# A change to a kernel

A Trainium2 kernel in Tile. Each change is traced through the code before it is run; then its result is given, and at the end why.

## The inputs

From the reference program:

~~~python
kernel_name = 'mk_gnn_preln_d1_gnn_r8_ca77dd'
_drawn_inputs = setup_inputs
def setup_inputs(seed: int=0):
    np.random.seed(seed)
    _w = jnp.asarray
    def _rec_inputs():
        import jax
        import jax.numpy as jnp
        _gk = jax.random.key(seed)
        x = -0.000202 + 1 * jax.random.normal(jax.random.fold_in(_gk, 1), (6250, 128), jnp.float32)
        src = jax.random.randint(jax.random.fold_in(_gk, 2), (200000,), 0, 6250, jnp.int32)
        dst = jnp.minimum((6250 * jax.random.uniform(jax.random.fold_in(_gk, 3), (200000,)) ** 2.0).astype(jnp.int32), 49999)
        _o = jnp.argsort(dst, stable=True)
        src = src[_o]
        dst = dst[_o]
        edge_attr_20 = jax.random.uniform(jax.random.fold_in(_gk, 11), (200000, 20), jnp.float32, 0.0, 1)
        edge_weight1 = jax.random.uniform(jax.random.fold_in(_gk, 13), (200000, 1), jnp.float32, 0.0, 1)
        return (x, src, dst, edge_attr_20, edge_weight1)
    x, src, dst, edge_attr_20, edge_weight1 = _rec_inputs()
    def _L0_gnn_setup():
        import jax, jax.numpy as jnp
        import numpy as np
        N_ATOMS = 6250
        N_PAIRS = 200000
        F = 128
        NF = 128
        RBF = 20
        LOG2 = float(np.log(2.0))
        def shifted_softplus(x):
            return jax.nn.softplus(x) - LOG2
        key = jax.random.key(seed)
        ks = jax.random.split(key, 12)
        inv = lambda n: 1.0 / np.sqrt(n)
        return {'atomic_embedding': jax.random.normal(ks[0], (N_ATOMS, F), jnp.float32), 'pair_indices': jax.random.randint(ks[1], (2, N_PAIRS), 0, N_ATOMS, jnp.int32), 'f_ij': jax.random.uniform(ks[2], (N_PAIRS, RBF), jnp.float32), 'f_ij_cutoff': jax.random.uniform(ks[3], (N_PAIRS, 1), jnp.float32), 'W_in': jax.random.normal(ks[4], (F, NF), jnp.float32) * inv(F), 'W_f1': jax.random.normal(ks[5], (RBF, NF), jnp.float32) * inv(RBF), 'b_f1': jnp.zeros((NF,), jnp.float32), 'W_f2': jax.random.normal(ks[6], (NF, NF), jnp.float32) * inv(NF), 'b_f2': jnp.zeros((NF,), jnp.float32), 'W_o1': jax.random.normal(ks[7], (NF, F), jnp.float32) * inv(NF), 'b_o1': jnp.zeros((F,), jnp.float32), 'W_o2': jax.random.normal(ks[8], (F, F), jnp.float32) * inv(F), 'b_o2': jnp.zeros((F,), jnp.float32)}
    _L0_gnn_all = _L0_gnn_setup()
    _L0_gnn_in = {k: v for k, v in _L0_gnn_all.items() if k in ('W_in', 'W_f1', 'b_f1', 'W_f2', 'b_f2', 'W_o1', 'b_o1', 'W_o2', 'b_o2')}
    del _L0_gnn_all
    return {'x': x, 'src': src, 'dst': dst, 'edge_attr_20': edge_attr_20, 'edge_weight1': edge_weight1, 'L0_gnn_W_in': _L0_gnn_in['W_in'], 'L0_gnn_W_f1': _L0_gnn_in['W_f1'], 'L0_gnn_b_f1': _L0_gnn_in['b_f1'], 'L0_gnn_W_f2': _L0_gnn_in['W_f2'], 'L0_gnn_b_f2': _L0_gnn_in['b_f2'], 'L0_gnn_W_o1': _L0_gnn_in['W_o1'], 'L0_gnn_b_o1': _L0_gnn_in['b_o1'], 'L0_gnn_W_o2': _L0_gnn_in['W_o2'], 'L0_gnn_b_o2': _L0_gnn_in['b_o2']}
def setup_inputs(seed=0):
    import zlib
    import numpy as np
    out = dict(_drawn_inputs(seed))
    spreads = {'L0_gnn_b_f1': (0.0, 0.1),
     'L0_gnn_b_f2': (0.0, 0.1),
     'L0_gnn_b_o1': (0.0, 0.1),
     'L0_gnn_b_o2': (0.0, 0.1)}
    factors = {}
    for name, (base, spread) in spreads.items():
        noise = np.random.default_rng([zlib.crc32(name.encode()), seed]).standard_normal(out[name].shape)
        drawn = base * np.exp(spread * noise) if base else spread * noise
        out[name] = jnp.asarray(drawn.astype(out[name].dtype))
    for name, factor in factors.items():
        out[name] = (out[name] * factor).astype(out[name].dtype)
    return out
~~~

## The kernel

This version passes the check below. Parts that the changes do not touch are left out, as marked.

~~~python
from contextlib import ExitStack
import concourse.bass as bass
import concourse.tile as tile
from concourse import mybir
from concourse._compat import with_exitstack
F32 = mybir.dt.float32
BF16 = mybir.dt.bfloat16
I32 = mybir.dt.int32
I16 = mybir.dt.int16
F16 = mybir.dt.float16
AF = mybir.ActivationFunctionType
ALU = mybir.AluOpType
AX = mybir.AxisListType
PSUM = bass.MemoryType.PSUM
# ... lines 15 to 17 left out
P = 128
SC = 1024
SEG = 512
GRP = 8
# ... lines 22 to 29 stand in the diff
PREP_GAP = 9
TAIL_AHEAD = 5
WIN = 42
NR = 3 * WIN
# ... lines 34 to 36 left out
def tile_gnn(ctx: ExitStack, tc: tile.TileContext, x, fB, cT, srcT, srcr, dstr, win_, wf1, wf2, bias, bo1c, wo1,
# ... lines 38 to 40 left out
    NP = x.shape[0]
    NB, RB, BE = fB.shape
    EP = NB * BE
    KF = 6 * RB
    K1 = KF + 3
    FE = RB * BE // P
    NSC = EP // SC
    HALF = NSC // 2
    spread = big(NSC)
    NCH = -(-n_edges // P)
    NQ = -(-NCH // 4)
# ... lines 52 to 60 left out
    CE = min(128, EP // P)
    GN = NP // GRP
# ... lines 63 to 68 stand in the diff
            scat[q + 3] += min(4, NCH - 4 * q)
    for q in mpq[1::2]:
# ... lines 71 to 73 left out
    cp = ctx.enter_context(tc.tile_pool(name="cp", bufs=1))
    dp = ctx.enter_context(tc.tile_pool(name="dp", bufs=1, space=DRAM))
    edge = ctx.enter_context(ExitStack())
    ld = edge.enter_context(tc.tile_pool(name="ld", bufs=3))
    wk = edge.enter_context(tc.tile_pool(name="wk", bufs=2))
    sp_ = edge.enter_context(tc.tile_pool(name="sp", bufs=5))
    ps = edge.enter_context(tc.tile_pool(name="ps", bufs=2, space=PSUM))
    accs = []
# ... lines 82 to 85 left out
    reld = dp.tile([NSC, SC], BF16, name="reld")
    src16 = dp.tile([NSC, SC], I16, name="src16")
    fsd = dp.tile([NB, 6, RB * BE], BF16, name="fsd")
    dropd = dp.tile([P, EP // P], BF16, name="dropd")
    con = cp.tile([P, 16], F32, name="con")
    loads = {}
    st = {}
    fst = {}
    idt = cp.tile([P, P], F32, name="idt")
    x_sb = cp.tile([P, NPT, P], F32, name="x_sb")
    win_sb = cp.tile([P, P], F32, name="win_sb")
    w1f = wk.tile([K1, P], F32, tag="a", name="w1f")
    w2 = cp.tile([P, P], F32, name="w2")
    bf = cp.tile([3, P], F32, name="bf")
    bo2b = cp.tile([P, P], F32, name="bo2b")
    bo1_sb = cp.tile([P, 1], F32, name="bo1_sb")
    nbo1 = cp.tile([P, 1], F32, name="nbo1")
    srcT_sb = cp.tile([P, EP // P], I16, name="srcT_sb")
    cT_sb = cp.tile([P, EP // P], F32, name="cT_sb")
    wo1_sb = cp.tile([P, P], F32, name="wo1_sb")
    wo2_sb = cp.tile([P, P], F32, name="wo2_sb")
    accT = cp.tile([P, NP], F32, name="accT")
# ... lines 108 to 110 left out
    onesb = cp.tile([P, P], BF16, name="onesb")
    onesf = cp.tile([P, P], F32, name="onesf")
    thr = cp.tile([P, GRP - 1], F32, name="thr")
    ge = cp.tile([P, 4 * RKQ, GRP + 1], BF16, name="ge")
    dropT = cp.tile([P, EP // P], BF16, name="dropT")
    mos = []
    for i in range(2):
        mo_ = cp.tile([P, 132], F32, name=f"mo{i}")
        mos.append(mo_)
    rowid = con[:, 0:1]
    wgt = con[:, 1:2]
    wgt2 = con[:, 2:3]
    trash = con[:, 3:4]
    half = con[:, 4:5]
    lane = con[:, 13:14]
    def zero_piece(eng, k, j, parts=1):
        v = accs[k].rearrange("(p t) f -> p (t f)", p=P).rearrange("p (r e) -> r p e", r=ZR)
        w = ACC_R // ZR // parts
        for h in range(parts):
            eng.dma_start(v[j][:, h * w:(h + 1) * w], zero[:, :w])
    def xt_load(g):
        o, T = groups[g]
# ... lines 133 to 135 left out
        o, T = groups[g]
# ... lines 137 to 146 left out
        T = groups[g][1]
# ... lines 148 to 152 left out
        o, T = groups[g]
# ... lines 154 to 165 left out
        T = groups[g][1]
# ... lines 167 to 171 left out
        T = groups[g][1]
# ... lines 173 to 176 left out
        T = groups[g][1]
# ... lines 178 to 182 left out
        T = groups[g][1]
# ... lines 184 to 187 left out
        T = groups[g][1]
# ... lines 189 to 192 left out
        T = groups[g][1]
        nc.scalar.copy(pst[g]["x3"][:, :T, 1], pst[g]["rm"][:, :T])
    def prep_x3(g):
        o, T = groups[g]
# ... lines 197 to 201 left out
        o, T = groups[g]
# ... lines 203 to 205 left out
    def fb_load(b):
        t_ = ld.tile([P, FE], F32, tag="fb", name="fb", bufs=2)
        nc.sync.dma_start(t_, fB[b].rearrange("r e -> (r e)").rearrange("(p e) -> p e", p=P))
        fst[b] = {"f": t_}
    def fb_1(b):
        f3 = wk.tile([P, 3, FE], BF16, tag="f3", name="f3", bufs=2)
# ... lines 212 to 219 left out
    def fb_4(b):
        f3 = fst[b]["f3"]
# ... lines 222 to 227 left out
    def load_sc(s):
        n = min(SC, NQ * SEG - s * SC)
        pp, hh, nh = s % HALF, s // HALF, n // SEG
# ... lines 231 to 234 left out
        sb = ld.tile([P, SC], I16, tag="sb", name="sb")
# ... lines 236 to 266 left out
    def s1_eq(q):
        if q in mpi:
            return
        sb = loads[q // 2][1]
# ... lines 271 to 281 left out
    def s2_pe_x(q):
        wn = loads[q // 2][3]
        j = q % 2
        xg = ps.tile([P, 4, P], F32, tag="A", name="xg", bufs=4)
        for c in range(4):
            nc.tensor.matmul(xg[:, c, :], st[q]["oh"][:, c * P:(c + 1) * P], wn[:, j, :], start=True, stop=True)
# ... lines 288 to 294 stand in the diff
        st[q]["W"] = W
    def s2_copy(q):
        xc = wk.tile([P, 4, P], F32, tag="xc", name="xc")
        for c in range(4):
# ... lines 299 to 305 stand in the diff
        if q in mpi:
            return
        m = st[q]["m"]
        st[q]["p"] = []
        for h in range(2):
            pp = ps.tile([P, 2, 256], F32, tag="B", name="pp", bufs=4)
# ... lines 312 to 315 left out
    def s3_copy(q, h):
        if q in mpi:
            return
        if h == 0:
            st[q]["s"] = sp_.tile([P, 4, 132], F32, tag="s", name="s")
        nc.scalar.copy(st[q]["s"][:, 2 * h:2 * h + 2, :129], st[q]["p"][h][:, :, :129])
    def s3_idx(q):
        if q in mpi:
            return
        s = st[q]["s"]
        jf = sp_.tile([P, 4], F32, tag="jf", name="jf")
        if late.get("jg") != q // 8:
            late["jg"] = q // 8
            late["jd"] = sp_.tile([P, 32], F32, tag="jd", name="jd", bufs=2)
            q8 = q // 8 * 32
            n8 = min(32, EP // P - q8)
            nc.vector.tensor_scalar(late["jd"][:, :n8], srcT_sb[:, q8:q8 + n8], trash, None, op0=ALU.subtract)
        jd = late["jd"][:, 4 * (q % 8):4 * (q % 8) + 4]
        ji = sp_.tile([P, 4], I32, tag="ji", name="ji")
        nc.vector.scalar_tensor_tensor(jf, s[:, :, 128], wgt2, jd, op0=ALU.is_lt, op1=ALU.mult)
        nc.vector.tensor_scalar(ji, jf, trash, None, op0=ALU.add)
        st[q]["ji"] = ji
    def acc_of(k):
        if k < K1_END:
            return 0
# ... lines 341 to 348 left out
    def scatter(s, ji):
        k = acc_of(sc_n[0])
        sc_n[0] += 1
        nc.gpsimd.indirect_dma_start(out=accs[k][:, :], out_offset=bass.IndirectOffsetOnAxis(ap=ji, axis=0), in_=s,
# ... lines 353 to 378 stand in the diff
        o = ps_t.rearrange("p (j c) -> p j c", c=4 * w)
        v = src.rearrange("p (j c) -> p j c", c=4 * w)
# ... lines 381 to 418 stand in the diff
        pm = wk.tile([P, 4, SLOTS], BF16, tag="pm", name="pm")
        for c in range(4):
# ... lines 421 to 446 stand in the diff
        if s == 0:
            mp[q]["ms"] = wk.tile([P, 4, PW], BF16, tag="ms", name="mst", bufs=2 * RND)
        nc.scalar.copy(mp[q]["ms"][:, s, :3 * P + 3], mp[q].pop(("q", s))[:, :3 * P + 3])
    def perm_loc(q):
        lo = wk.tile([P, 4], F32, tag="lo", name="lo", bufs=2 * RND)
        nc.vector.tensor_tensor(lo, mp[q]["ms"][:, :, 3 * P], mp[q]["ms"][:, :, 3 * P + 1], op=ALU.add)
        mp[q]["lo"] = lo
    def over_pe(q):
        h = mpi[q] % 2 * OVC
        t = ps.tile([P, 512], F32, tag="B", name="po", bufs=4)
# ... lines 457 to 463 stand in the diff
        mp[q]["po"] = t
    def over_out(q):
        h = mpi[q] % 2 * OVC
        mo = mos[mpi[q] // 2 % 2]
        nc.scalar.copy(mo[h:h + OVC, :P + 3], mp[q].pop("po")[h:h + OVC, :P + 3])
    def over_idx(q):
        mo = mos[mpi[q] // 2 % 2]
        so = sp_.tile([P, 2], F32, tag="ovs", name="ovs", bufs=2)
# ... lines 472 to 482 left out
        eq = wk.tile([P, P], F32, tag="oeq", name="oeq", bufs=1)
        nc.vector.tensor_scalar(eq, mp[q].pop("row")[:, :P], mp[q]["so"][:, 1:2], None, op0=ALU.is_equal)
        mp[q]["eq"] = eq
    def over_sum(q):
        t = ps.tile([P, 512], F32, tag="B", name="osum", bufs=4)
        nc.tensor.matmul(t[:, :132], mp[q]["eq"], mos[mpi[q] // 2 % 2][:, :132], start=True, stop=True)
        mp[q]["sum"] = t
    def over_copy(q):
        s = sp_.tile([P, 132], F32, tag="os", name="os", bufs=2)
        nc.scalar.copy(s, mp[q].pop("sum")[:, :132])
        mp[q]["os"] = s
    def over_ji(q):
        s, so = mp[q]["os"], mp[q]["so"]
        jd = sp_.tile([P, 2], F32, tag="ojd", name="ojd", bufs=2)
        nc.vector.tensor_scalar(jd[:, 0:1], so[:, 1:2], trash, None, op0=ALU.subtract)
        nc.vector.scalar_tensor_tensor(jd[:, 1:2], s[:, 131:132], wgt2, jd[:, 0:1], op0=ALU.is_lt, op1=ALU.mult)
        ji = sp_.tile([P, 1], I32, tag="oji", name="oji", bufs=2)
        nc.vector.tensor_scalar(ji, jd[:, 1:2], trash, None, op0=ALU.add)
        mp[q]["ji"] = ji
    def over_scatter(q):
# ... lines 503 to 509 stand in the diff
    def unit_pe(r, s, h):
        ts = []
        for g in range(2):
            t = ps.tile([P, 512], F32, tag="B", name="un", bufs=4)
            ts.append(t)
        qs = mpq[r * RND:(r + 1) * RND]
# ... lines 516 to 519 left out
                    nc.tensor.matmul(ts[g][:, :HN], mp[q]["ms"][v, s, k * P:(k + 1) * P],
                                     mp[q]["oh"][v, h * HN:(h + 1) * HN], start=(q == qs[0] and k == 0),
                                     stop=(q == qs[-1] and k == 2))
        un[r, s, h] = ts
    def unit_evac(r, s, h):
        for g, t in enumerate(un.pop((r, s, h))):
# ... lines 526 to 529 left out
            else:
                nc.vector.tensor_tensor(v, t[:, :HN], v, op=ALU.add)
    def s3_scatter(q):
        if q in mpi:
            return
        for c in range(nchunks(q)):
            scatter(st[q]["s"][:, c, :P], st[q]["ji"][:, c:c + 1])
# ... lines 537 to 556 stand in the diff
        for j in range(ZR * 4 // 10):
            zero_piece(nc.gpsimd, 0, j)
        fts = []
        for i in range(3):
            ft_ = cp.tile([P, SC], BF16, name=f"ft{i}")
            fts.append(ft_)
            nc.gpsimd.memset(ft_[96:P, :], 1.0)
        nc.gpsimd.iota(iot, pattern=[[1, GN]], base=0, channel_multiplier=0, allow_small_or_imprecise_dtypes=True)
        xt_load(0)
# ... lines 566 to 572 stand in the diff
        nc.sync.dma_start(w2, wf2)
# ... lines 574 to 582 stand in the diff
        nc.vector.memset(dropT, 0.0)
        nc.vector.memset(ge[:, :, 0:1], 1.0)
        nc.vector.memset(ge[:, :, GRP:], 0.0)
        nc.vector.tensor_scalar(tri, iot[:, :P], lane, None, op0=ALU.is_gt)
        nc.vector.tensor_scalar(thr, iot[:, 1:GRP], float(GN), None, op0=ALU.mult)
        def split3(dst, src, rows, c0, tag):
            p = wk.tile([rows, 3, P], BF16, tag="e", name=f"{tag}_parts")
            r = wk.tile([rows, P], F32, tag="l", name=f"{tag}_rem")
            nc.vector.tensor_copy(p[:, 0], src)
            nc.vector.tensor_tensor(r, src, p[:, 0], op=ALU.subtract)
            nc.vector.tensor_copy(p[:, 1], r)
            nc.vector.tensor_tensor(p[:, 2], r, p[:, 1], op=ALU.subtract)
            nc.vector.tensor_scalar(dst, p[:, 0], con[:rows, c0:c0 + 1], None, op0=ALU.mult)
# ... lines 596 to 616 stand in the diff
        prep_norm(0)
        prep_tp(0)
        fb_2(0)
        prep_relu(0)
# ... lines 621 to 632 stand in the diff
        nc.vector.memset(ones3, 1.0)
        b2p = cp.tile([3, P], BF16, name="b2p")
        split3(b2p, bf, 3, 10, "b2")
        b2rep = cp.tile([3, 4, P], BF16, name="b2rep")
        nc.gpsimd.tensor_copy(b2rep, b2p.unsqueeze(1).to_broadcast([3, 4, P]))
# ... lines 638 to 644 stand in the diff
        for mo_ in mos:
            nc.vector.tensor_copy(mo_[:, 131:132], wgt)
        if NQ > 2:
# ... lines 648 to 653 left out
        def at(i, point, fn, *a):
            hooks.setdefault((i, point), []).append((fn, a))
# ... lines 656 to 658 left out
        def late_cols():
            w = -(-(EP // P - CE) // 2)
# ... lines 661 to 682 stand in the diff
            at(Z3[j] if spread else 0, "L", zero_piece, nc.sync, 3, j)
        for g in range(1, NG):
            if not spread:
# ... lines 686 to 716 left out
        def late_bias():
            nc.vector.tensor_scalar(nbo1, bo1_sb, -1.0, None, op0=ALU.mult)
            bb = wk.tile([P, 4, P], F32, tag="rm", name="bb", bufs=1)
            nc.vector.tensor_copy(bb[:, 0], bo1_sb.to_broadcast([P, P]))
            bps = ps.tile([P, 4, P], F32, tag="B", name="bps", bufs=4)
            nc.tensor.matmul(bps[:, 0], bb[:, 0], wo2_sb, start=True, stop=True)
            late["bps"] = bps
        def late_add():
            nc.vector.tensor_tensor(bo2b, bo2b, late["bps"][:, 0], op=ALU.add)
        def r0_load(g):
            o, T = tgroups[g]
            t_ = wk.tile([P, 4, P], F32, tag="pm", name="r0t")
            nc.sync.dma_start(t_[:, :T], accs[0][o:o + T * P, :].rearrange("(t p) f -> p t f", p=P))
            pst["r", g] = t_
        def r0_tp(g):
            T = tgroups[g][1]
            tp = ps.tile([P, 4, P], F32, tag="B", name="rtp", bufs=4)
# ... lines 734 to 749 left out
        for t in range(0, NPT, 4):
            i = mid + 8 * (t // 4) if spread else 0
            at(min(i + 9, NQ + 1), "D2", x_bias, t)
        for g in range(len(tgroups)):
            i = ret_at + 3 + g
# ... lines 755 to 761 stand in the diff
            at(i - 1, "D1", rank_own, r)
# ... lines 763 to 772 stand in the diff
                at(q + 5 + s // 2, "A0", perm_out, q, s)
# ... lines 774 to 776 left out
            if mpi[q] % 2:
                at(q + 5, "D2", over_idx, q)
                at(q + 6, "PE2", over_row, q)
                at(q + 7, "D1", over_eq, q)
                at(q + 8, "PE2", over_sum, q)
# ... lines 782 to 798 stand in the diff
            run(i, "A0")
            run(i, "D0")
            if 0 <= i - 3 < NQ:
                s3_idx(i - 3)
            if i < NQ:
# ... lines 804 to 828 left out
            run(i, "D2")
            if 0 <= i - 3 < NQ:
                s3_scatter(i - 3)
            run(i, "S")
        assert not hooks, hooks.keys()
# ... lines 834 to 847 stand in the diff
    with tc.For_i(0, trips, 1) as ci:
        dcol = wk.tile([P, 1], I32, bufs=1, tag="dcol", name="dcol")
        nc.sync.dma_start(dcol, dstr.rearrange("s (e o) -> (s e) o", o=1)[bass.ds(ci * P, P), :])
        rcol = wk.tile([P, 1], BF16, bufs=1, tag="rcol", name="rcol")
        nc.sync.dma_start(rcol, reld.rearrange("s (e o) -> (s e) o", o=1)[bass.ds(ci * P, P), :])
        scol = wk.tile([P, 1], I32, bufs=1, tag="scol", name="scol")
        nc.sync.dma_start(scol, srcr.rearrange("s (e o) -> (s e) o", o=1)[bass.ds(ci * P, P), :])
        ccol = wk.tile([P, 1], F32, bufs=1, tag="ccol", name="ccol")
# ... lines 856 to 862 stand in the diff
        fsel = fsd.rearrange("b g (r e) -> b (g r) e", r=RB)
        nc.sync.dma_start(ft[:KF, :], fsel[bass.ds(ci // (BE // P), 1), :, bass.ds((ci % (BE // P)) * P, P)]
                          .rearrange("o m e -> (o m) e"))
        x3 = wk.tile([P, 3, P], BF16, tag="pt", name="fx3")
# ... lines 867 to 882 left out
        nc.scalar.activation(e, e, AF.Ln, bias=half, scale=0.5)
# ... lines 884 to 890 stand in the diff
        nc.vector.scalar_tensor_tensor(m[:, :P], W, ok[:, 3:4], xw, op0=ALU.mult, op1=ALU.mult)
        eq = wk.tile([P, P], F32, tag="eq", name="feq")
        nc.vector.tensor_tensor(eq, sb, scol.to_broadcast([P, P]), op=ALU.is_equal)
        pp = ps.tile([P, 132], F32, tag="B", name="fpp", bufs=4)
        nc.tensor.matmul(pp[:, :129], eq, m[:, :129], start=True, stop=True)
        s = wk.tile([P, P], F32, tag="l", name="fs")
        nc.scalar.copy(s, pp[:, :P])
        dlt = wk.tile([P, 2], F32, bufs=1, tag="dlt", name="dlt")
        nc.vector.tensor_scalar(dlt[:, 0:1], scol, trash, None, op0=ALU.subtract)
        nc.vector.scalar_tensor_tensor(dlt[:, 1:2], pp[:, 128:129], wgt2, dlt[:, 0:1], op0=ALU.is_lt, op1=ALU.mult)
        ji = wk.tile([P, 1], I32, bufs=1, tag="fji", name="fji")
        nc.vector.tensor_scalar(ji, dlt[:, 1:2], trash, None, op0=ALU.add)
        nc.gpsimd.indirect_dma_start(out=accs[1][:, :], out_offset=bass.IndirectOffsetOnAxis(ap=ji[:, 0:1], axis=0),
                                     in_=s, in_offset=None, compute_op=ALU.add)
    edge.close()
    la = ctx.enter_context(tc.tile_pool(name="la", bufs=TAIL_AHEAD + 2))
    tk = ctx.enter_context(tc.tile_pool(name="tk", bufs=3))
    pt = ctx.enter_context(tc.tile_pool(name="pt", bufs=2, space=PSUM))
    with tc.manual_schedule():
        tl = {}
        TG = len(tgroups)
        def t_load(g, k):
            o, T = tgroups[g]
            t_ = la.tile([P, 4, P], F32, tag=f"a{k}", name="ta_in")
            nc.sync.dma_start(t_[:, :T], accs[k][o:o + T * P, :].rearrange("(t p) f -> p t f", p=P))
            tl.setdefault(g, {})[k] = t_
        def t_sum1(g):
            T = tgroups[g][1]
            a2 = tl[g][2]
            nc.gpsimd.tensor_tensor(a2[:, :T], a2[:, :T], tl[g][3][:, :T], op=ALU.add)
        def t_sum2(g):
            T = tgroups[g][1]
            a1 = tl[g][1]
            eng = nc.vector if g % 2 else nc.gpsimd
# ... lines 925 to 976 left out
        for j in range(-1, TG + 4):
# ... lines 978 to 992 left out
                t_ln(j - 1)
# ... lines 994 to 1001 stand in the diff
def big(n_sc):
# ... lines 1003 to 1017 left out
def _layout(inputs):
# ... lines 1019 to 1026 left out
    np_ = -(-n // P) * P
# ... lines 1028 to 1033 left out
    n_sc = ep // SC
    caps = np.array(base_caps(np_, n_sc), np.float32)
    lane = np.arange(P)
    con = np.zeros((P, 16), np.float32)
    con[:, 0] = lane // 3
    con[:, 1] = np.power(3.0, 63.0 - lane)
    con[:, 2] = 2.0 * con[:, 1]
    con[:, 3] = np_ + lane
    con[:, 4] = 0.5
    con[:, 13] = lane
    con[:n_sc // 2, 5] = caps[:n_sc // 2]
    con[:n_sc // 2, 6] = caps[n_sc // 2:]
    part = np.array([0, 1, 2, 0, 1, 0])
    for r in range(6 * rb + 3):
        con[r, 7 + (part[r // rb] if r < 6 * rb else r - 6 * rb)] = 1.0
    for r in range(3):
        con[r, 10 + r] = 1.0
    idt = np.eye(P).astype(np.float32)
    wf1, bf1 = np.asarray(inputs[p + "W_f1"]), np.asarray(inputs[p + "b_f1"])
    return {
        "x": xp,
        "fB": fp.reshape(-1, be, rb).transpose(0, 2, 1),
        "cT": np.pad(c[:, 0], (0, pad)).reshape(-1, P).T,
        "srcT": srcp.reshape(-1, P).T,
        "srcr": srcp.reshape(-1, SC),
# ... lines 1059 to 1069 left out
def kernel(**inputs):
# ... lines 1071 to 1076 left out
    for name, a in _layout(inputs).items():
        a = np.ascontiguousarray(a)
        arrays[f"in_{name}_dram"] = a
        args.append(nc.dram_tensor(f"in_{name}_dram", a.shape, mybir.dt.from_np(a.dtype), kind="ExternalInput").ap())
    args.append(nc.dram_tensor("out_0_dram", (n_nodes, P), F32, kind="ExternalOutput").ap())
# ... lines 1082 to 1085 left out
~~~

## The check

Each version is built for the chip and then run in the instruction-level simulator with its race detector on. The run must end, and the outputs must be finite and agree with the reference within bounds. A version can fail by a data race, a semaphore race, a deadlock, NaN or inf, wrong values, a read of memory that it has not written, or a refusal by the build. The simulator fills memory that was never written with NaN and refuses most reads of bytes that still belong to an earlier tile. Tile gives a tile its slot at its first write; tiles of one tag take their slots in the order in which the code first writes them, while other ready work may be reordered; a deadlock over slots is found when the kernel is built.

## Change 1, to the kernel above

~~~diff
--- before.py
+++ after.py
@@ -22,8 +22,9 @@
 CAP = 64
 OVC = 64
 SLOTS = GRP * CAP + OVC
-MP0 = 14
-MPS = 3
+MP0 = 5
+MPGAPS = (3,)
+MPEND = 5
 RND = 4
 RKQ = 8
 PW = 388
@@ -63,6 +64,7 @@
     HN = GN // 2
     mpq = sorted_quads(NQ)
     mpi = {q: n for n, q in enumerate(mpq)}
+    plain = {q: n for n, q in enumerate(q for q in range(NQ) if q not in mpi)}
     scat = [0] * (NQ + 12)
     for q in range(NQ):
         if q not in mpi:
@@ -288,7 +290,7 @@
         st[q]["xg"] = xg
     def s2_pe_w(q):
         W = ps.tile([P, 4, P], F32, tag="A", name="W", bufs=4)
-        nc.tensor.matmul(W.rearrange("p c f -> p (c f)"), ones3[:, :P], b2rep.rearrange("k c f -> k (c f)"),
+        nc.tensor.matmul(W.rearrange("p c f -> p (c f)"), ones3, b2rep.rearrange("k c f -> k (c f)"),
                          start=True, stop=False)
         for c in range(4):
             nc.tensor.matmul(W[:, c, :], st[q]["a"][:, c * P:(c + 1) * P], w2, start=False, stop=(c == 3))
@@ -299,7 +301,7 @@
             nc.scalar.mul(xc[:, c, :], st[q]["xg"][:, c, :], cT_sb[:, 4 * q + c:4 * q + c + 1])
         st[q]["xc"] = xc
     def s2_m(q):
-        m = ms[q % 3]
+        m = part_new(q) if q in mpi else ms[plain[q] % 2]
         nc.vector.tensor_tensor(m[:, :, :P], st[q]["W"], st[q]["xc"], op=ALU.mult)
         st[q]["m"] = m
     def s3_pe(q):
@@ -353,26 +355,31 @@
                                      in_offset=None, compute_op=ALU.add)
     rk = {}
     mp = {}
+    def quad_cols(t, q, d, n):
+        v = t[:, 4 * q:4 * (q + d * (n - 1)) + 4]
+        return v if n == 1 else bass.AP(v.tensor, v.offset, [v.ap[0], [4 * d, n], [1, 4]])
     def rank_group(r):
-        q0 = mpq[RKQ * r]
-        w = 4 * MPS
-        v = srcT_sb[:, 4 * q0:4 * q0 + w * RKQ].rearrange("p (j c) -> p j c", c=w)[:, :, :4]
+        qs = mpq[RKQ * r:RKQ * r + RKQ]
+        nc4 = 4 * len(qs)
         srcf = wk.tile([P, 4 * RKQ], F32, tag="srcf", name="srcf", bufs=1)
-        nc.vector.tensor_copy(srcf.rearrange("p (j c) -> p j c", c=4), v)
-        n = [P, 4 * RKQ, GRP - 1]
-        nc.vector.tensor_tensor(ge[:, :, 1:GRP], srcf.unsqueeze(2).to_broadcast(n), thr.unsqueeze(1).to_broadcast(n),
-                                op=ALU.is_ge)
+        for k, q, d, n in runs(qs):
+            o = srcf[:, 4 * k:4 * (k + n)]
+            nc.vector.tensor_copy(o if n == 1 else o.rearrange("p (j c) -> p j c", c=4), quad_cols(srcT_sb, q, d, n))
+        srcf = srcf[:, :nc4]
+        n = [P, nc4, GRP - 1]
+        nc.vector.tensor_tensor(ge[:, :nc4, 1:GRP], srcf.unsqueeze(2).to_broadcast(n),
+                                thr.unsqueeze(1).to_broadcast(n), op=ALU.is_ge)
         G = wk.tile([P, 4 * RKQ, GRP], BF16, tag="G", name="G", bufs=1)
-        nc.vector.tensor_tensor(G, ge[:, :, :GRP], ge[:, :, 1:], op=ALU.subtract)
+        nc.vector.tensor_tensor(G[:, :nc4], ge[:, :nc4, :GRP], ge[:, :nc4, 1:], op=ALU.subtract)
         cnt = wk.tile([P, 4 * RKQ], F32, tag="cnt", name="cnt", bufs=1)
-        nc.vector.tensor_reduce(cnt, ge[:, :, 1:GRP], axis=AX.X, op=ALU.add)
+        nc.vector.tensor_reduce(cnt[:, :nc4], ge[:, :nc4, 1:GRP], axis=AX.X, op=ALU.add)
         loc = wk.tile([P, 4 * RKQ], F32, tag="loc", name="loc", bufs=1)
-        nc.vector.scalar_tensor_tensor(loc, cnt, float(-GN), srcf, op0=ALU.mult, op1=ALU.add)
+        nc.vector.scalar_tensor_tensor(loc[:, :nc4], cnt[:, :nc4], float(-GN), srcf, op0=ALU.mult, op1=ALU.add)
         ext = wk.tile([P, 4 * RKQ, 3], BF16, tag="ext", name="ext")
-        nc.vector.tensor_copy(ext[:, :, 0], loc)
-        nc.vector.tensor_tensor(ext[:, :, 1], loc, ext[:, :, 0], op=ALU.subtract)
-        nc.vector.tensor_copy(ext[:, :, 2], cnt)
-        rk[r] = {"G": G, "cnt": cnt, "ext": ext}
+        nc.vector.tensor_copy(ext[:, :nc4, 0], loc[:, :nc4])
+        nc.vector.tensor_tensor(ext[:, :nc4, 1], loc[:, :nc4], ext[:, :nc4, 0], op=ALU.subtract)
+        nc.vector.tensor_copy(ext[:, :nc4, 2], cnt[:, :nc4])
+        rk[r] = {"G": G[:, :nc4], "cnt": cnt[:, :nc4], "ext": ext, "n": nc4, "qs": qs}
     def before_me(ps_t, src, w):
         n = src.shape[1]
         nc.tensor.matmul(ps_t, tri, src, start=True, stop=False)
@@ -381,38 +388,41 @@
         for k in range(1, 4):
             nc.tensor.matmul(o[:, :, k * w:], onesb, v[:, :, :(4 - k) * w], start=False, stop=(k == 3))
     def rank_count(r):
+        n = rk[r]["n"]
         t = ps.tile([P, 512], F32, tag="B", name="rkp", bufs=4)
-        before_me(t[:, :4 * RKQ * GRP], rk[r]["G"].rearrange("p x g -> p (x g)"), GRP)
+        before_me(t[:, :n * GRP], rk[r]["G"].rearrange("p x g -> p (x g)"), GRP)
         rk[r]["ps"] = t
     def rank_own(r):
-        pr = wk.tile([P, 4 * RKQ, GRP], F32, tag="pr", name="pr", bufs=1)
-        nc.vector.tensor_tensor(pr, rk[r]["ps"][:, :4 * RKQ * GRP].rearrange("p (x g) -> p x g", g=GRP), rk[r]["G"],
+        n = rk[r]["n"]
+        pr = wk.tile([P, 4 * RKQ, GRP], F32, tag="pr", name="pr", bufs=1)[:, :n]
+        nc.vector.tensor_tensor(pr, rk[r]["ps"][:, :n * GRP].rearrange("p (x g) -> p x g", g=GRP), rk[r]["G"],
                                 op=ALU.mult)
-        rank = wk.tile([P, 4 * RKQ], F32, tag="rank", name="rank", bufs=1)
+        rank = wk.tile([P, 4 * RKQ], F32, tag="rank", name="rank", bufs=1)[:, :n]
         nc.vector.tensor_reduce(rank, pr, axis=AX.X, op=ALU.add)
-        ov = wk.tile([P, 4 * RKQ], BF16, tag="ov", name="ov", bufs=1)
+        ov = wk.tile([P, 4 * RKQ], BF16, tag="ov", name="ov", bufs=1)[:, :n]
         nc.vector.tensor_scalar(ov, rank, float(CAP), None, op0=ALU.is_ge)
         rk[r]["rank"], rk[r]["ov"] = rank, ov
     def rank_over(r):
         t = ps.tile([P, 512], F32, tag="B", name="rko", bufs=4)
-        before_me(t[:, :4 * RKQ], rk[r]["ov"], 1)
+        before_me(t[:, :rk[r]["n"]], rk[r]["ov"], 1)
         rk[r]["po"] = t
     def rank_slot(r):
-        q0 = mpq[RKQ * r]
-        w = 4 * MPS
-        po = rk[r]["po"][:, :4 * RKQ]
+        n = rk[r]["n"]
+        po = rk[r]["po"][:, :n]
         ov = rk[r]["ov"]
-        a = wk.tile([P, 4 * RKQ], F32, tag="ra", name="ra", bufs=1)
+        a = wk.tile([P, 4 * RKQ], F32, tag="ra", name="ra", bufs=1)[:, :n]
         nc.vector.scalar_tensor_tensor(a, rk[r]["cnt"], float(CAP), rk[r]["rank"], op0=ALU.mult, op1=ALU.add)
         t = wk.tile([P, 4 * RKQ], F32, tag="rt", name="rt", bufs=1)
-        nc.vector.scalar_tensor_tensor(t, po, float(GRP * CAP), a, op0=ALU.add, op1=ALU.subtract)
-        nc.vector.tensor_tensor(t, t, ov, op=ALU.mult)
-        nc.vector.tensor_tensor(a, a, t, op=ALU.add)
-        nc.vector.scalar_tensor_tensor(t, po, float(OVC), ov, op0=ALU.is_ge, op1=ALU.mult)
+        tn = t[:, :n]
+        nc.vector.scalar_tensor_tensor(tn, po, float(GRP * CAP), a, op0=ALU.add, op1=ALU.subtract)
+        nc.vector.tensor_tensor(tn, tn, ov, op=ALU.mult)
+        nc.vector.tensor_tensor(a, a, tn, op=ALU.add)
+        nc.vector.scalar_tensor_tensor(tn, po, float(OVC), ov, op0=ALU.is_ge, op1=ALU.mult)
         pos = wk.tile([P, 4 * RKQ], F32, tag="pos", name="pos")
-        nc.vector.scalar_tensor_tensor(pos, t, 4096.0, a, op0=ALU.mult, op1=ALU.add)
-        d = dropT[:, 4 * q0:4 * q0 + w * RKQ].rearrange("p (j c) -> p j c", c=w)[:, :, :4]
-        nc.vector.tensor_copy(d, t.rearrange("p (j c) -> p j c", c=4))
+        nc.vector.scalar_tensor_tensor(pos[:, :n], tn, 4096.0, a, op0=ALU.mult, op1=ALU.add)
+        for k, q, d, m in runs(rk[r]["qs"]):
+            o = t[:, 4 * k:4 * (k + m)]
+            nc.vector.tensor_copy(quad_cols(dropT, q, d, m), o if m == 1 else o.rearrange("p (j c) -> p j c", c=4))
         rk[r] = {"pos": pos, "ext": rk[r]["ext"]}
     def perm_oh(q):
         r, j = divmod(mpi[q], RKQ)
@@ -421,26 +431,24 @@
             nc.vector.tensor_scalar(pm[:, c], iot[:, :SLOTS], rk[r]["pos"][:, 4 * j + c:4 * j + c + 1], None,
                                     op0=ALU.is_equal)
         mp.setdefault(q, {})["pm"] = pm
-    def part_cast(q, k):
-        if k == 0:
-            mp.setdefault(q, {})["pt"] = wk.tile([P, 4, PW], BF16, tag="pt", name="pt")
-        src_ = st[q]["m"][:, :, :P] if k == 0 else mp[q]["rem"]
-        nc.scalar.copy(mp[q]["pt"][:, :, k * P:(k + 1) * P], src_)
+    def high(t):
+        return t.bitcast(BF16)[:, :, 1::2]
+    def part_new(q):
+        mp.setdefault(q, {})["pt"] = wk.tile([P, 4, PW], F32, tag="pt", name="pt")
+        return mp[q]["pt"]
     def part_rem(q, k):
         pt = mp[q]["pt"]
+        a = pt[:, :, (k - 1) * P:k * P]
+        nc.vector.tensor_tensor(pt[:, :, k * P:(k + 1) * P], a, high(a), op=ALU.subtract)
         if k == 1:
-            rem = wk.tile([P, 4, P], F32, tag="rem", name="rem", bufs=1)
-            nc.vector.tensor_tensor(rem, st[q]["m"][:, :, :P], pt[:, :, :P], op=ALU.subtract)
-            mp[q]["rem"] = rem
             r, j = divmod(mpi[q], RKQ)
             nc.vector.tensor_copy(pt[:, :, 3 * P:3 * P + 3], rk[r]["ext"][:, 4 * j:4 * j + 4])
         else:
-            nc.vector.tensor_tensor(pt[:, :, 2 * P:3 * P], mp[q]["rem"], pt[:, :, P:2 * P], op=ALU.subtract)
             del st[q]
     def permute(q, s):
         t = ps.tile([P, 512], F32, tag="B", name="pq", bufs=4)
         for c in range(4):
-            nc.tensor.matmul(t[:, :3 * P + 3], mp[q]["pm"][:, c, s * P:(s + 1) * P], mp[q]["pt"][:, c, :3 * P + 3],
+            nc.tensor.matmul(t[:, :3 * P + 3], mp[q]["pm"][:, c, s * P:(s + 1) * P], high(mp[q]["pt"][:, c:c + 1, :3 * P + 3])[:, 0],
                              start=(c == 0), stop=(c == 3))
         mp[q]["q", s] = t
     def perm_out(q, s):
@@ -457,7 +465,7 @@
         o = t[h:h + OVC]
         for c in range(4):
             w = mp[q]["pm"][:, c, GRP * CAP:]
-            pt = mp[q]["pt"][:, c]
+            pt = high(mp[q]["pt"][:, c:c + 1])[:, 0]
             nc.tensor.matmul(o[:, :P + 3], w, pt[:, 2 * P:3 * P + 3], start=(c == 0), stop=False)
             nc.tensor.matmul(o[:, :P], w, pt[:, P:2 * P], start=False, stop=False)
             nc.tensor.matmul(o[:, :P], w, pt[:, :P], start=False, stop=(c == 3))
@@ -503,7 +511,7 @@
         scatter(mp[q]["os"][:, :P], mp[q]["ji"][:, 0:1])
     def unit_oh(r, s):
         for q in mpq[r * RND:(r + 1) * RND]:
-            so = wk.tile([P, GN], BF16, tag="so", name="so", bufs=RND + 1)
+            so = wk.tile([P, GN], BF16, tag="so", name="so", bufs=RND)
             nc.vector.tensor_scalar(so, iot, mp[q]["lo"][:, s:s + 1], None, op0=ALU.is_equal)
             mp[q]["oh"] = so
     un = {}
@@ -537,20 +545,20 @@
         del st[q]
     idx = {}
     late = {}
-    def load_idx(s):
-        dst_sb = wk.tile([HALF, SC], I32, tag="pm", name="dst_sb")
-        nc.sync.dma_start(dst_sb, dstr[s * HALF:(s + 1) * HALF])
-        src_i = wk.tile([HALF, SC], I32, tag="pm", name="src_i")
-        nc.sync.dma_start(src_i, srcr[s * HALF:(s + 1) * HALF])
-        idx[s] = (dst_sb, src_i)
+    def load_idx(s, lo, hi, tag, **kw):
+        dst_sb = wk.tile([HALF, hi - lo], I32, tag=tag, name="dst_sb", **kw)
+        nc.sync.dma_start(dst_sb, dstr[s * HALF:(s + 1) * HALF, lo:hi])
+        src_i = wk.tile([HALF, hi - lo], I32, tag=tag, name="src_i", **kw)
+        nc.sync.dma_start(src_i, srcr[s * HALF:(s + 1) * HALF, lo:hi])
+        idx[s, lo] = (dst_sb, src_i)
     def src_cols(a, b):
         t_ = wk.tile([P, b - a], I32, tag="pt", name="srci")
         nc.sync.dma_start(t_, srcT[:, a:b])
         nc.gpsimd.tensor_copy(srcT_sb[:, a:b], t_)
-    def src_cast(s, eng):
-        s16 = wk.tile([HALF, SC], I16, tag="pt", name="s16")
-        eng.tensor_copy(s16, idx[s][1])
-        nc.sync.dma_start(src16[s * HALF:(s + 1) * HALF, :], s16)
+    def src_cast(s, lo, hi, eng, tag, **kw):
+        s16 = wk.tile([HALF, hi - lo], I16, tag=tag, name="s16", **kw)
+        eng.tensor_copy(s16, idx[s, lo][1])
+        nc.sync.dma_start(src16[s * HALF:(s + 1) * HALF, lo:hi], s16)
     with tc.manual_schedule():
         nc.scalar.preload_act_table_set("natural_log_exp_and_others")
         nc.gpsimd.memset(zero, 0.0)
@@ -566,7 +574,7 @@
         nc.scalar.dma_start(con, consts)
         fb_load(0)
         nc.scalar.dma_start(idt, ident)
-        load_idx(0)
+        load_idx(0, 0, SC, "pm")
         nc.sync.dma_start(win_sb, win_)
         nc.sync.dma_start(w1f, wf1)
         src_cols(0, CE)
@@ -574,9 +582,9 @@
         nc.sync.dma_start(bf, bias[0:1, :].to_broadcast([3, P]))
         nc.sync.dma_start(cT_sb[:, :CE], cT[:, :CE])
         base_i = cp.tile([HALF, 2, 2], I32, name="base_i")
-        ext = cp.tile([HALF, 4], F32, name="ext")
+        ext = cp.tile([HALF, 6], F32, name="ext")
         onesc = cp.tile([P, 1], F32, name="onesc")
-        ones3 = cp.tile([3, 512], BF16, name="ones3")
+        ones3 = cp.tile([3, P], BF16, name="ones3")
         nc.vector.memset(onesc, 1.0)
         nc.vector.memset(onesb, 1.0)
         nc.vector.memset(onesf, 1.0)
@@ -596,21 +604,22 @@
             for k in range(1, 3):
                 nc.vector.scalar_tensor_tensor(dst, p[:, k], con[:rows, c0 + k:c0 + k + 1], dst, op0=ALU.mult,
                                                op1=ALU.add)
-        def rel(s):
-            dst_sb = idx[s][0]
-            nc.vector.tensor_scalar(base_i[:, s, :], dst_sb[:, ::SEG], con[:HALF, 5 + s:6 + s], 0.0, op0=ALU.min,
-                                    op1=ALU.max)
-            rel_f = wk.tile([HALF, SC], F32, tag="f3", name="rel_f", bufs=2)
+        def rel(s, lo, hi, tag, **kw):
+            dst_sb = idx[s, lo][0]
+            k0, k1 = lo // SEG, hi // SEG
+            b_ = base_i[:, s, k0:k1]
+            nc.vector.tensor_scalar(b_, dst_sb[:, ::SEG], con[:HALF, 5 + s:6 + s], 0.0, op0=ALU.min, op1=ALU.max)
+            rel_f = wk.tile([HALF, hi - lo], F32, tag="f3", name="rel_f", bufs=2)
             nc.vector.tensor_tensor(
-                rel_f.rearrange("p (h e) -> p h e", h=2), dst_sb.rearrange("p (h e) -> p h e", h=2),
-                base_i[:, s, :].unsqueeze(2).to_broadcast([HALF, 2, SEG]), op=ALU.subtract)
-            rel_b = wk.tile([HALF, SC], BF16, tag="pt", name="rel_b")
+                rel_f.rearrange("p (h e) -> p h e", e=SEG), dst_sb.rearrange("p (h e) -> p h e", e=SEG),
+                b_.unsqueeze(2).to_broadcast([HALF, k1 - k0, SEG]), op=ALU.subtract)
+            rel_b = wk.tile([HALF, hi - lo], BF16, tag=tag, name="rel_b", **kw)
             nc.vector.tensor_scalar(rel_b, rel_f, 255.0, None, op0=ALU.min)
-            nc.sync.dma_start(reld[s * HALF:(s + 1) * HALF, :], rel_b)
+            nc.sync.dma_start(reld[s * HALF:(s + 1) * HALF, lo:hi], rel_b)
             return rel_f
-        def rel_ext(s, rel_f):
-            nc.vector.tensor_reduce(ext[:, s:s + 1], rel_f, axis=AX.X, op=ALU.max)
-            nc.vector.tensor_reduce(ext[:, 2 + s:3 + s], rel_f, axis=AX.X, op=ALU.min)
+        def rel_ext(k, rel_f):
+            nc.vector.tensor_reduce(ext[:, k:k + 1], rel_f, axis=AX.X, op=ALU.max)
+            nc.vector.tensor_reduce(ext[:, 3 + k:4 + k], rel_f, axis=AX.X, op=ALU.min)
         prep_stat(0)
         prep_rs0(0)
         fb_1(0)
@@ -621,12 +630,12 @@
         prep_mm(0)
         fb_3(0)
         fb_4(0)
-        rel0 = rel(0)
+        rel0 = rel(0, 0, SC, "pt")
         prep_x1(0)
         prep_rm(0)
         prep_x2(0)
         prep_x3(0)
-        src_cast(0, nc.gpsimd)
+        src_cast(0, 0, SC, nc.gpsimd, "pt")
         ws = cp.tile([K1, P], BF16, name="ws")
         split3(ws, w1f, K1, 7, "w1")
         load_sc(0)
@@ -638,7 +647,7 @@
         for j in range(ZR * 4 // 10, ZR):
             zero_piece(nc.gpsimd, 0, j)
         ms = []
-        for i in range(3):
+        for i in range(2):
             m_ = cp.tile([P, 4, 132], F32, name=f"m{i}")
             nc.vector.tensor_copy(m_[:, :, 128:129], wgt.unsqueeze(1).to_broadcast([P, 4, 1]))
             ms.append(m_)
@@ -661,22 +670,19 @@
             src_cols(CE, CE + w)
             src_cols(CE + w, EP // P)
             nc.sync.dma_start(cT_sb[:, CE:], cT[:, CE:])
-        if spread:
-            at(3, "D2", rel_ext, 0, rel0)
-        else:
-            rel_ext(0, rel0)
+        at(3 if spread else 0, "D2", rel_ext, 0, rel0)
         if CE < EP // P:
             at(7, "L", late_cols)
-        def second_half():
-            r = rel(1)
-            src_cast(1, nc.vector)
-            rel_ext(1, r)
-        if spread:
-            at(12, "L", load_idx, 1)
-            at(14, "D2", second_half)
-        else:
-            load_idx(1)
-            second_half()
+        def half_piece(k, tag, **kw):
+            lo, hi = k * SEG, (k + 1) * SEG
+            r = rel(1, lo, hi, tag, **kw)
+            src_cast(1, lo, hi, nc.vector, tag, **kw)
+            rel_ext(1 + k, r)
+        kw = {"bufs": 2 * RND}
+        for k in range(2):
+            i = 2 + 2 * k if spread else 0
+            at(i, "L", lambda k=k: load_idx(1, k * SEG, (k + 1) * SEG, "ms", **kw))
+            at(i + 2 if spread else i, "D2", lambda k=k: half_piece(k, "ms", **kw))
         for j in range(ZR):
             at(Z2[j] if spread else 0, "L", zero_piece, nc.sync, 2, j)
         for j in range(ZR):
@@ -755,7 +761,7 @@
             at(min(i, NQ + 2), "L", r0_load, g)
             at(min(i + 2, NQ + 3), "PE2", r0_tp, g)
             at(min(i + 3, NQ + 4), "D1", r0_add, g)
-        for r in range(len(mpq) // RKQ):
+        for r in range(-(-len(mpq) // RKQ)):
             i = mpq[RKQ * r]
             at(i - 4, "D2", rank_group, r)
             at(i - 2, "PE2", rank_count, r)
@@ -763,10 +769,8 @@
             at(i, "PE2", rank_over, r)
             at(i + 1, "D1", rank_slot, r)
         for q in mpq:
-            at(q + 2, "A2", part_cast, q, 0)
             at(q + 2, "D2", part_rem, q, 1)
             at(q + 2, "D2", perm_oh, q)
-            at(q + 3, "A1", part_cast, q, 1)
             at(q + 3, "D2", part_rem, q, 2)
             for s in range(4):
                 at(q + 4 + s // 2, "PE2", permute, q, s)
@@ -782,17 +786,18 @@
                 at(q + 9, "A0", over_copy, q)
                 at(q + 9, "D1", over_ji, q)
                 at(q + 9, "S", over_scatter, q)
+        last = mpq[-1]
         for r in range(len(mpq) // RND):
-            i = mpq[RND * r + RND - 1]
             for u in range(8):
                 s, h = divmod(u, 2)
-                k = i + 8 + u // 2 * MPS + u % 2
+                n = RND * (r + 1) + s
+                k = (mpq[n] + 5 if n < len(mpq) else last + 8 + 2 * s) + h
                 if h == 0:
                     at(k - 1, "D2", unit_oh, r, s)
                 at(k, "PE2", unit_pe, r, s, h)
                 at(k + 1, "D0", unit_evac, r, s, h)
         s1_pe(0)
-        for i in range(NQ + 6):
+        for i in range(max(NQ + 6, last + 17)):
             if i % 2 == 0 and i // 2 + 2 <= (NQ - 1) // 2:
                 load_sc(i // 2 + 2)
             run(i, "L")
@@ -834,14 +839,14 @@
     nc.sync.dma_start(dropd, dropT)
     dmax = cp.tile([P, 1], F32, name="dmax")
     nc.vector.tensor_reduce(dmax, dropT, axis=AX.X, op=ALU.max)
-    flagf = cp.tile([HALF, 4], F32, name="flagf")
-    nc.vector.tensor_scalar(flagf[:, 0:2], ext[:, 0:2], float(WIN), None, op0=ALU.is_ge)
-    nc.vector.tensor_scalar(flagf[:, 2:4], ext[:, 2:4], 0.0, None, op0=ALU.is_lt)
+    flagf = cp.tile([HALF, 6], F32, name="flagf")
+    nc.vector.tensor_scalar(flagf[:, 0:3], ext[:, 0:3], float(WIN), None, op0=ALU.is_ge)
+    nc.vector.tensor_scalar(flagf[:, 3:6], ext[:, 3:6], 0.0, None, op0=ALU.is_lt)
     fps = ps.tile([1, 8], F32, tag="A", name="fps", bufs=4)
-    nc.tensor.matmul(fps[:, 0:4], onesc[:HALF], flagf, start=True, stop=True)
-    nc.tensor.matmul(fps[:, 4:5], onesc, dmax, start=True, stop=True)
+    nc.tensor.matmul(fps[:, 0:6], onesc[:HALF], flagf, start=True, stop=True)
+    nc.tensor.matmul(fps[:, 6:7], onesc, dmax, start=True, stop=True)
     flag1 = cp.tile([1, 1], F32, name="flag1")
-    nc.vector.tensor_reduce(flag1, fps[:, 0:5], axis=AX.X, op=ALU.max)
+    nc.vector.tensor_reduce(flag1, fps[:, 0:7], axis=AX.X, op=ALU.max)
     flagi = cp.tile([1, 1], I32, name="flagi")
     nc.vector.tensor_scalar(flagi, flag1, 0.0, float(NCH), op0=ALU.is_gt, op1=ALU.mult)
     trips = nc.values_load(flagi, min_val=0, max_val=NCH, skip_runtime_bounds_check_because="0 or the number of chunks")
@@ -856,7 +861,7 @@
         nc.sync.dma_start(ccol, cT[:, bass.ds(ci, 1)])
         xcol = wk.tile([P, 1], BF16, bufs=1, tag="xcol", name="xcol")
         nc.sync.dma_start(xcol, dropd[:, bass.ds(ci, 1)])
-        sb = wk.tile([P, P], I32, bufs=1, tag="rem", name="fsb")
+        sb = wk.tile([P, P], I32, bufs=1, tag="oeq", name="fsb")
         nc.sync.dma_start(sb, srcr.rearrange("s e -> (s e)")[bass.ds(ci * P, P)].unsqueeze(0).to_broadcast([P, P]))
         ft = wk.tile([P, P], BF16, tag="oh", name="fft")
         nc.vector.memset(ft[96:P, :], 1.0)
@@ -884,7 +889,7 @@
         a = wk.tile([P, P], F32, tag="a", name="fa")
         nc.vector.scalar_tensor_tensor(a, z, 0.0, e, op0=ALU.max, op1=ALU.add)
         W = ps.tile([P, P], F32, tag="A", name="fW", bufs=4)
-        nc.tensor.matmul(W, ones3[:, :P], b2rep[:, 0, :], start=True, stop=False)
+        nc.tensor.matmul(W, ones3, b2rep[:, 0, :], start=True, stop=False)
         nc.tensor.matmul(W, a, w2, start=False, stop=True)
         m = wk.tile([P, 132], F32, tag="xc", name="fm")
         nc.vector.tensor_copy(m[:, 128:129], wgt)
@@ -994,8 +999,20 @@
             if 0 <= j - 4 < TG:
                 t_out(j - 4)
 def sorted_quads(nq):
-    qs = list(range(MP0, nq - 15, MPS))
-    return qs[:len(qs) // RKQ * RKQ]
+    qs, q = [], MP0
+    while q < nq - MPEND:
+        qs.append(q)
+        q += MPGAPS[(len(qs) - 1) % len(MPGAPS)]
+    return qs[:len(qs) // RND * RND]
+def runs(qs):
+    out, k = [], 0
+    while k < len(qs):
+        n, d = 1, qs[k + 1] - qs[k] if k + 1 < len(qs) else 1
+        while k + n < len(qs) and qs[k + n] == qs[k] + n * d:
+            n += 1
+        out.append((k, qs[k], d, n))
+        k += n
+    return out
 def node_groups(n):
     first = min(EARLY_N, n)
     return [(0, first // P)] + [(o, min(2, (n - o) // P)) for o in range(first, n, 256)]
~~~

### Trace

1. Hunks in order.
   - Constants: `MP0 = 5`, `MPGAPS = (3,)`, `MPEND = 5`; `MPS` is gone.
   - A `plain` map numbers the unsorted quads.
   - `s2_pe_w` and the loop body use the whole of `ones3`, now [3, P].
   - `s2_m` writes `part_new(q)` (tag "pt") for a sorted quad, else `ms[plain[q] % 2]`.
   - Ranking takes `qs` lists, with `quad_cols`, `runs` and a short last group.
   - `part_cast` and tag "rem" go; "pt" becomes F32, read through `high`.
   - Tag "so" drops from 5 to 4 slots.
   - The second half's index work goes in two pieces through tag "ms"; `ext` and `flagf` get six columns.
   - `fsb` moves to tag "oeq". The unit schedule and loop length change. `sorted_quads` is rewritten.

2. Sizes. `NCH = -(-200000 // 128)` = 1563 and `NQ` = 391. `x` has 6272 rows, so `GN` = 784 and `HN` = 392. The old list was 14, 17, ..., 371 (120 quads). The new loop runs while q < 386, giving 5, 8, ..., 383 (127 quads), cut to a multiple of `RND`: 124, last 374. Rank groups number 16, the last with 4 quads; unit rounds number 31. `mpi[374]` is 123, odd, so every overflow pair is complete.

3. Does the loop reach every hook? The largest unit hook is `last + 8 + 2*3 + 1 + 1` = 390. The range is max(397, 391) = 397, so `assert not hooks` is not tripped by it. The earliest ranking hook is `rank_group(0)` at 5 - 4 = 1, not negative.

4. Ranking at the start. `rank_group(0)` at step 1 reads quads 5 to 26, columns 20 to 107. `src_cols(0, CE)` filled columns 0 to 127 before the loop. Group 1 starts at quad 29 and runs at step 25, after `late_cols` at step 7. Group 0 follows with count 3, own 4, over 5, slot 6 at "D1"; `perm_oh(5)` and `part_rem(5, 1)` come at step 7. The data exists before each read.

5. `runs([5, 8, ..., 26])` starts with d = 3, grows n to 8, and returns one run (0, 5, 3, 8). `quad_cols` takes columns 20:108 and builds [[partition], [12, 8], [1, 4]]; the last index is 20 + 84 + 3 = 107, inside the slice. Dim 0 is kept and later dims stay in the row, which is what the Trainium skill's SBUF page asks of an operand. Group 15 has `nc4` = 16: `t[:, :128]` goes to `before_me`, whose c = 32 divides 128, and for `ov` c = 4 divides 16. `perm_oh` indexes j = 0 to 3 there, so the unwritten tail of `pos` and `ext` is not read.

6. Arithmetic of `high`. `t.bitcast(BF16)[:, :, 1::2]` takes the upper half of each F32 word, a truncation to 8 significant bits. The question is whether three such parts hold the value. a - high(a) keeps at most 16 bits and is exact; the next subtraction leaves at most 8, which the third part holds whole. `permute` sends 387 columns, and `3 * P:3 * P + 3` was filled with bf16 values widened to F32, whose upper halves are exact. Column 387 is never read by a matmul: `over_pe` stops at `3 * P + 3`. The operand starts 2 bytes past a word, legal for a 2-byte dtype by the Trainium skill's operand alignment rule. The values agree.

7. Who writes `pt` before `part_rem`? `s2_m` writes `m[:, :, :P]` into the F32 tile. The removed `part_cast(q, 0)` at "A2" of q + 2 already needed `st[q]["m"]`, and "D2" of the same step ran after it, so `part_rem(q, 1)` finds it. The second remainder at q + 3 "D2" precedes `permute` at q + 4 "PE2". Sorted quads skip `s3_pe`, so the absent weight column 128 is not missed.

8. Slots of "pt". pt(q) lives from at most q + 2 to `permute` at q + 5; pt(q + 3) takes the other slot. At step 7 "L", `late_cols` takes two "pt" tiles. If `s2_m(5)` falls in step 7, both precede it and are released by GpSimd copies issued earlier in program order. The call site of `s2_m` is left out; a call in step 6 would leave the two loads one slot between them. The old "A2" hook at q + 2 points to step 7 without proving it.

9. Two `ms` tiles. Plain quads run 0 to 4, 6, 7, 9, 10. Quad 9 reuses quad 6's tile, and quad 2 reuses quad 0's, whose `s3_pe` falls no later than step 2: `s3_idx(0)` at step 3 reads the copied result and no other call stands before it in that step. The order closes.

10. Tag "so" with 4 slots. In the body k = mpq[n] + 5 + h, so `unit_oh` of the next s comes at mpq[n] + 7 "D2", after the last `unit_pe` at mpq[n] + 6. In the tail `unit_oh` for s is at last + 7 + 2s, the same step as `unit_pe` for s - 1, h = 1. Would it overwrite `mp[q]["oh"]` first? The step body prints L, A0, D0, then left-out lines, then `run(i, "D2")`, then S. "PE2" can only stand in the left-out part, before D2. The old reads are issued first, and four slots suffice.

11. PSUM tag "B" in the tail. `unit_pe` takes 2 of 4 slots each step from 382 to 389; `unit_evac` at "D0" of the next step frees them before that step's "PE2". `over_sum` at 382 adds one tile, freed at "A0" of 383. Body steps already carried two `un` with two `pq` tiles, so four carried tiles is not exceeded.

12. The "ms" loan. Pieces use 4 tiles each: two of 2048 bytes, two of 1024, under 3104. Eight in all for `bufs` = 8. They finish at steps 4 and 6; the first `mst` is at step 10. `rel` on a piece gives `dst_sb[:, ::SEG]` one column and `base_i[:, 1, k:k + 1]`, shapes equal. `rel_f` in "f3" is made and read within one hook. `rel0` is read at step 3 as before. Rows past `HALF` are loaded by `load_sc` near step 196.

13. Flags. Columns 0 to 2 hold maxima and 3 to 5 minima, all written at steps 3, 4 and 6. `fps[:, 0:6]` and `6:7` are both written before the reduce of 0:7. The second `start=True` clears bits, not data, by the PSUM page of the Trainium skill.

14. Space per partition: "pt" +6208, `ms` -2112, "so" -1568, "rem" -2048, `ones3` -768, a few words for `ext` and `flagf`. The net is about -270 bytes, so space does not grow.

15. Tag "pm" at the end. The last `pm` is written at step 376, three steps later than before, while `r0_load` takes "pm" tiles from `ret_at + 3`. An overlap could make VectorE wait for a later PE transpose. `ret_at` and `mid` stand in left-out lines, so no cycle can be shown.

16. Weighing. No printed line gives a wrong value, an unwritten read or a space refusal. The open places are slot order in "pt" at step 7 and "pm" near step 376, both a deadlock if they fail. The riskiest new access is the strided upper-half read of `pt`, closed by the exact remainders in `part_rem` and the F32 copy of `ext`. The forecast is a pass, with deadlock as the main alternative.

Verdict before the run: it passes the check (chance of passing: 68 in 100).

### Result

The version passed the check.

## Why change 1 passed

A near version failed with a data race:

~~~text
PsumBankConflict: PSUM bank conflict (core 0): PE WRITE(W_311) and the earlier PE WRITE(W_311) both use PSUM bank 5, partitions 0-31, and nothing orders them: the earlier instruction is PE instruction #22 and engine PE is only synchronized with PE instructions through #6. PSUM collision: two Tensor Engine matmuls from different row tiles (stationary operands at SBUF partitions 0 and 32, tiling mode 32x128) write the same PSUM bank quadrant (partitions 0-127 and 0-127) without ordering. The PE array runs different row tiles of one tiling mode concurrently; on trn2 this is NRT error 1004 (PSUM_COLLISION) at 4 or more fp32 columns per matmul and silently wrong sums at 1-2 columns.
[cut]
~~~

From that version to this one (the hunks that bear on the fault; 11 others are left out):

~~~diff
--- before.py
+++ after.py
@@ -98,5 +99,5 @@
     w1f = wk.tile([K1, P], F32, tag="a", name="w1f")
     w2 = cp.tile([P, P], F32, name="w2")
-    bf = wk.tile([P, P], F32, tag="a", name="bf")
+    bf = cp.tile([3, P], F32, name="bf")
     bo2b = cp.tile([P, P], F32, name="bo2b")
     bo1_sb = cp.tile([P, 1], F32, name="bo1_sb")
@@ -289,9 +291,8 @@
     def s2_pe_w(q):
         W = ps.tile([P, 4, P], F32, tag="A", name="W", bufs=4)
+        nc.tensor.matmul(W.rearrange("p c f -> p (c f)"), ones3, b2rep.rearrange("k c f -> k (c f)"),
+                         start=True, stop=False)
         for c in range(4):
-            nc.tensor.matmul(W[:, c, :], st[q]["a"][:, c * P:(c + 1) * P], w2, start=(c == 0), stop=False)
-        for c in range(4):
-            v = slice(32 * c, 32 * c + 32)
-            nc.tensor.matmul(W[:, c, :], onesb[v], b2p[v], start=False, stop=(c == 3))
+            nc.tensor.matmul(W[:, c, :], st[q]["a"][:, c * P:(c + 1) * P], w2, start=False, stop=(c == 3))
         st[q]["W"] = W
     def s2_copy(q):
@@ -576,9 +580,10 @@
         src_cols(0, CE)
         nc.sync.dma_start(w2, wf2)
-        nc.sync.dma_start(bf, bias[0:1, :].to_broadcast([P, P]))
+        nc.sync.dma_start(bf, bias[0:1, :].to_broadcast([3, P]))
         nc.sync.dma_start(cT_sb[:, :CE], cT[:, :CE])
         base_i = cp.tile([HALF, 2, 2], I32, name="base_i")
         ext = cp.tile([HALF, 6], F32, name="ext")
         onesc = cp.tile([P, 1], F32, name="onesc")
+        ones3 = cp.tile([3, P], BF16, name="ones3")
         nc.vector.memset(onesc, 1.0)
         nc.vector.memset(onesb, 1.0)
@@ -635,10 +640,13 @@
         split3(ws, w1f, K1, 7, "w1")
         load_sc(0)
-        b2p = cp.tile([P, P], BF16, name="b2p")
-        split3(b2p, bf, P, 10, "b2")
+        nc.vector.memset(ones3, 1.0)
+        b2p = cp.tile([3, P], BF16, name="b2p")
+        split3(b2p, bf, 3, 10, "b2")
+        b2rep = cp.tile([3, 4, P], BF16, name="b2rep")
+        nc.gpsimd.tensor_copy(b2rep, b2p.unsqueeze(1).to_broadcast([3, 4, P]))
         for j in range(ZR * 4 // 10, ZR):
             zero_piece(nc.gpsimd, 0, j)
         ms = []
-        for i in range(3):
+        for i in range(2):
             m_ = cp.tile([P, 4, 132], F32, name=f"m{i}")
             nc.vector.tensor_copy(m_[:, :, 128:129], wgt.unsqueeze(1).to_broadcast([P, 4, 1]))
@@ -1055,5 +1065,5 @@
         con[r, 7 + (part[r // rb] if r < 6 * rb else r - 6 * rb)] = 1.0
     for r in range(3):
-        con[r::32, 10 + r] = 1.0
+        con[r, 10 + r] = 1.0
     idt = np.eye(P).astype(np.float32)
     wf1, bf1 = np.asarray(inputs[p + "W_f1"]), np.asarray(inputs[p + "b_f1"])
~~~

The place where the near version broke is the bias put into `W` in `s2_pe_w`. `W` is [P, 4, P] in F32, 512 columns, which is one 2 KiB PSUM bank, and every matmul of `s2_pe_w` writes it. The passing code adds the bias with one matmul, `ones3` against `b2rep`. Its three rows start at partition 0, so only one row tile is used. The four `st[q]["a"]` matmuls that follow are not split into row slices.

The near version added the bias with `onesb[v], b2p[v]`, where `v = slice(32 * c, 32 * c + 32)`. That gives four matmuls with stationary operands at partitions 0, 32, 64 and 96, all writing that bank. Its message names two writes of `W_311`, bank 5, operands at partitions 0 and 32, mode 32x128, PE synchronized only through #6 while the earlier write is #22. The pair is likely c = 0 and c = 1.

The deciding rule is in the message and in the Trainium skill's PSUM page: different row tiles may not write one bank at the same time, and software must order them. Disjoint columns do not help. The supporting lines shrink `bf` and `b2p` to three rows, add `ones3` and `b2rep`, and set the split constants on three rows only.

The sort, rank and unit rescheduling also held in this run.

On a chip. No chip run of this version is shown, and a pass in the simulator leaves that open.

The trace in hindsight. The forecast was right. Recounted: 127 quads cut to 124, last 374, 16 rank groups, 31 rounds, last unit hook at 390, space about -272 bytes.

No step decided the near fault: step 1 only lists `ones3`, and no later step asks which row tiles write `W`. Step 6, called the riskiest access, is sound: remainders of at most 16 and then 8 bits make the three parts exact.

Steps 8 and 15 stayed open on left-out lines (the call of `s2_m`, `ret_at`); the pass settles that no deadlock arises there. Step 9's "no other call stands before it in that step" is loose: the runs of "L", "A0" and "D0" stand before `s3_idx(0)`, though no printed hook there calls `s3_pe` or `s3_copy`. Step 10 places "PE2" in left-out lines, and step 12's "near step 196" also depends on the value of `EP`, which the printed lines do not give. The trace named no definite second fault.

To carry over. When a small-K matmul that accumulates into a PSUM tile is changed, check the start partition of each stationary operand: slices at different 32-partition starts are different row tiles, and in one tiling mode they must not write the same PSUM bank quadrant without ordering, even at disjoint columns.
